# A change to a kernel

A Trainium2 kernel in raw Bass. Each change is traced through the code before it is run; then its result is given, and at the end why.

## The inputs

From the reference program:

~~~python
kernel_name = 'mk_adj_preln_d4_adj_r2_98d958'
~~~

The reference program's inputs, by name, type and shape:

~~~text
x: float32 [5120, 64]
adj: float32 [5120, 5120]
L0_gnn_W_u: float32 [64, 64]
L0_gnn_diag_u: float32 [2048]
L0_gnn_par_u: float32 [2]
L0_gnn_W_i: float32 [64, 64]
L0_gnn_diag_i: float32 [3072]
L0_gnn_par_i: float32 [2]
L0_gnn_ln_gamma: float32 [64]
L0_gnn_ln_beta: float32 [64]
L2_gnn_weights: float32 [4, 64, 64]
L2_gnn_bias: float32 [64]
L3_gnn_W: float32 [64, 64]
L3_gnn_b: float32 [64]
~~~

## The kernel

This version passes the check below. Parts that the changes do not touch are left out, as marked.

~~~python
import concourse.bass as bass
from concourse import mybir
from contextlib import ExitStack
import numpy as np
F32 = mybir.dt.float32
ALU = mybir.AluOpType
ACT = mybir.ActivationFunctionType
AX = mybir.AxisListType
P = 128
N = 5120
D = 64
U = 2048
B = 512
# ... lines 14 to 24 stand in the diff
EPS = 1e-5
RD = SUB * D
class Chain:
    def __init__(self, eng, sem):
        self.eng, self.sem, self.n = eng, sem, 0
# ... lines 30 to 33 left out
WEIGH = [5, None, None, 4, None]
# ... lines 35 to 37 left out
class Plan:
    def __init__(self):
        self.tiles = []
        self.step_tile = []
        self.rows = []
# ... lines 43 to 49 left out
        turns = set()
        covered = {(0, m): set() for m in range(NB)}
        for p in range(PASSES):
# ... lines 53 to 63 left out
            for m, k in seq:
                while ready[p, k] > len(self.step_tile) or \
                        left[m] == 1 and WEIGH[p] and len(self.step_tile) + WEIGH[p] in turns:
                    self.step_tile.append(None)
                step, n = len(self.step_tile), len(self.tiles)
                diagonal = k == m and left[m] == 1 and m != order[-1]
                fed = step + READY[p] if diagonal and p + 1 < PASSES else ready.get((p + 1, k), 1 << 30)
                dual = p + 1 < PASSES and fed <= step + LAG
                self.step_tile.append(n)
                self.tiles.append((p, m, k, dual))
                self.first_own.setdefault((p, m), n)
                self.last_own[p, m] = n
                if dual:
                    covered[p + 1, m].add(k)
                    self.duals_in.setdefault(max(step, fed), []).append(n)
                left[m] -= 1
                if left[m] == 0:
                    if WEIGH[p]:
                        turns.add(step + WEIGH[p])
                    self.row_no[p, m] = len(self.rows)
                    self.end_step[p, m] = step
                    self.ended.setdefault(step, []).append(len(self.rows))
                    self.rows.append((p, m))
# ... lines 87 to 90 left out
        turns = sorted((self.end_step[p, m] + WEIGH[p], self.row_no[p, m]) for (p, m) in self.rows if WEIGH[p])
        self.weigh_no = {r: q for q, (_, r) in enumerate(turns)}
        self.own_no, self.dual_no, count = {}, {}, 0
        last_dual_step = {}
        for s, n in enumerate(self.step_tile):
            if n is not None:
                count += 1
                self.own_no[n] = count
            for n in self.duals_in.get(s, []):
                count += 1
                self.dual_no[n] = count
                p, m, k, _ = self.tiles[n]
# ... lines 103 to 107 left out
        events = sorted((self.end_step[p, m] + d, -d, self.row_no[p, m], j)
                        for (p, m) in self.rows for j, d in enumerate(MAKE[p]))
        self.made_no = {(r, j): i + 1 for i, (_, _, r, j) in enumerate(events)}
        self.part_saved_in = {}
        for i, row in enumerate(self.dual_rows):
# ... lines 113 to 115 left out
    def bank(self, r):
        i = r - NB * (PASSES - 1)
        return r % OWN_BANKS if i < 0 else [1, 2, 0, 3, 4][i % (OWN_BANKS + DUAL_BANKS)]
    def used_no(self, n):
        return self.dual_no.get(n, self.own_no[n])
    def rows_at(self, step, delay, *passes):
        return [r for r in self.ended.get(step - delay, []) if self.rows[r][0] in passes]
    def turns_at(self, step, delay=0):
        return [r for r, (p, m) in enumerate(self.rows) if WEIGH[p] and self.end_step[p, m] + WEIGH[p] == step - delay]
def gnn_stack(nc, x_d, adj_d, wu_d, du_d, pu_d, wi_d, di_d, pi_d, gam_d, bet_d, w2_d, b2_d, w3_d, b3_d, out_d):
    plan = Plan()
    ctx = ExitStack()
    with ctx:
        def sb(name, shape, dt=F32, stack=ctx):
# ... lines 130 to 142 stand in the diff
        total = sb("total", [P, NT])
        rstd = sb("rstd", [P, NT])
        minus_half = sb("minus_half", [P, NT])
        gam = sb("gam", [P, D])
        bet = sb("bet", [P, D])
        b2 = sb("b2", [P, D])
        b3 = sb("b3", [P, D])
        w_in = sb("w_in", [D, 2, D])
        w0 = sb("w0", [D, D])
        fold_weigh = sb("fold_weigh", [P, 3, 2 * D])
        w3 = sb("w3", [D, D])
# ... lines 154 to 178 stand in the diff
        stored = [sem(f"stored{s}") for s in range(STAGED)]
# ... lines 180 to 189 stand in the diff
        t_done = sem("t_done")
        t_copied = sem("t_copied")
        t_turned = sem("t_turned")
        t_ready = sem("t_ready")
# ... lines 194 to 199 left out
        ego_copied = sem("ego_copied")
# ... lines 201 to 208 left out
        rows_ready = sem("rows_ready")
# ... lines 210 to 213 left out
        x_ready = sem("x_ready")
        deg_ready = sem("deg_ready")
        dis_ready = sem("dis_ready")
        out_ready = sem("out_ready")
# ... lines 218 to 227 stand in the diff
        LN_START = [("start", m) for m in range(NB)]
        LN_H = [x for i in range(NB + 3) for x in ((("h", i),) if i < NB else ()) + ((("x", i - 3),) if i >= 3 else ())]
        LN_PASS = [(p, m) for p, m in plan.rows if p in (0, 3)]
        LN_NO = {x: i for i, x in enumerate(LN_START + LN_H + LN_PASS)}
        CENTRED_NO = {x: i for i, x in enumerate([x for x in LN_START + LN_H + LN_PASS if x[0] != "h"])}
# ... lines 233 to 247 stand in the diff
            return v[:, :].unsqueeze(1).broadcast_to(row_shape)
# ... lines 249 to 320 stand in the diff
                    if m >= 1:
                        pe.wait_ge(ego_copied, m)
                    for a in range(SUB):
                        last = nc.tensor.transpose(ego_turning[:, a * P:(a + 1) * P], S[:, m * SUB + a, :], ident[:, :])
                    last.then_inc(ego_turned, 1)
# ... lines 326 to 332 stand in the diff
                    for a in range(SUB):
                        last = nc.tensor.matmul(ego_product[:, a, :], ego_t[r % 2][0:D, a * P:(a + 1) * P],
                                                w_in[:, 0 if r * B < U else 1, :], start=True, stop=True)
                    last.then_inc(ego_mult, 1)
# ... lines 337 to 354 stand in the diff
                if i < NB:
                    pe.wait_ge(h_added, TOTAL_TILES - NB + i + 1)
                    if i >= 2:
                        pe.wait_ge(squared, LN_NO["h", i - 2] + 1)
                    for a in range(SUB):
                        last = nc.tensor.matmul(aux[i % 2][:, a * D:(a + 1) * D], h_acc[:, i, a * P:(a + 1) * P],
                                                fold_centred[:, :], start=True, stop=True)
                    last.then_inc(h_rows, 1)
                if i == NB:
                    pe.wait_ge(squared, LN_NO["h", NB - 1] + 1)
# ... lines 365 to 394 stand in the diff
                else:
                    pe.wait_ge(rows_ready, features_made(plan.row_no[p - 1, k], len(MAKE[p - 1]) - 1))
            for s in range(N_STEPS):
                if NB - 1 + s < END_STAGES:
                    end_of_layer(NB - 1 + s)
                n = plan.step_tile[s]
                if n is not None:
                    p, m, k, dual = plan.tiles[n]
                    pe.wait_ge(whole_in[slot(n)], 16 * (n // SLOTS + 1))
                    features_wait(p, k)
                    first, last_one = plan.first_own[p, m] == n, plan.last_own[p, m] == n
                    number = NB * p + (m if p % 2 == 0 else NB - 1 - m)
                    if first:
                        before = [r for r in range(number) if plan.bank(r) == plan.bank(number)]
                        if before:
                            pe.wait_ge(y_saved, before[-1] + 1)
                        elif plan.bank(number) >= OWN_BANKS:
                            pe.wait_ge(part_saved, len(plan.dual_rows))
                    multiply(FEATURES[p][:, of(k)], whole[slot(n)], own_bank[plan.bank(number)], first, last_one) \
                        .then_inc(multiplied, 1)
                for r in plan.rows_at(s, 1, *range(PASSES)):
                    pe.wait_ge(y_saved, r + 1)
                    p = plan.rows[r][0]
# ... lines 418 to 421 left out
                    for a in range(SUB):
                        turned_y = y_sb[r % 2][:, a * P:(a + 1) * P]
                        if p in (1, 2, 3):
                            last = nc.tensor.matmul(y_wide[:, a, :], turned_y, fold_weigh[:, p - 1, :], start=True, stop=True)
                        else:
                            last = nc.tensor.transpose(y_wide[:, a, :], turned_y, ident[:, :])
                    last.then_inc(y_rows, 1)
                for r in plan.turns_at(s):
                    q, (p, m) = plan.weigh_no[r], plan.rows[r]
                    pe.wait_ge(rows_ready, features_made(r, 0))
                    if q >= 1:
                        pe.wait_ge(feat_copied, q)
                    for a in range(SUB):
                        last = nc.tensor.transpose(aux[1][0:D, a * P:(a + 1) * P], SOURCE[p][:, m * SUB + a, :], ident[:, :])
                    last.then_inc(feat_turned, 1)
                for r in plan.turns_at(s, 1):
                    q, (p, m) = plan.weigh_no[r], plan.rows[r]
# ... lines 439 to 443 left out
                    for a in range(SUB):
                        last = nc.tensor.matmul(weighed[:, a, :], feat_t[q % 2][:, a * P:(a + 1) * P], WEIGHTS[p][:, :],
                                                start=True, stop=True)
                    last.then_inc(feat_mult, 1)
                for n in plan.duals_in.get(s, []):
                    p, m, k, _ = plan.tiles[n]
# ... lines 450 to 452 left out
                    first, last_one = plan.first_dual[row] == n, plan.last_dual[row] == n
                    if first and i >= 2:
                        pe.wait_ge(part_saved, i - 1)
                    multiply(FEATURES[p + 1][:, of(k)], whole[slot(n)], dual_bank[i % 2], first, last_one) \
                        .then_inc(multiplied, 1)
        @block.scalar
        def _(act):
            def square(row, v, out):
                if row[0] == "h":
                    act.wait_ge(h_rows, row[1] + 1)
                else:
                    act.wait_ge(centred, CENTRED_NO[row] + 1)
                nc.scalar.activation(out, v, ACT.Square).then_inc(squared, 1)
            def copy_ego(m):
# ... lines 467 to 502 stand in the diff
                    nc.scalar.activation(E[:, of(i), :], aux_rows[i % 2], ACT.Copy)
                    if i >= 2:
                        act.wait_ge(var_ready, LN_NO["h", i - 2] + 1)
                    square(("h", i), aux_rows[i % 2], sq[i % 2][:, :, :])
                if 0 <= i - 3 < NB:
# ... lines 508 to 529 stand in the diff
                for i in plan.part_saved_in.get(s, []):
                    p, m = plan.dual_rows[i]
                    act.wait_ge(multiplied, plan.dual_no[plan.last_dual[p, m]])
# ... lines 533 to 539 stand in the diff
                    if q >= 2:
                        act.wait_ge(feat_mult, q - 1)
                    nc.scalar.activation(feat_t[q % 2][:, :], aux[1][0:D, :], ACT.Copy).then_inc(feat_copied, 1)
                for r in plan.rows_at(s, 4, 4):
                    p, m = plan.rows[r]
# ... lines 545 to 550 left out
        def _(dve):
            chain = Chain(dve, dve_step)
            stt = nc.vector.scalar_tensor_tensor
            def centre(row, v, m, out):
                chain.step(nc.vector.tensor_reduce(total[:, of(m)], v, AX.X, ALU.add))
                stt(out, over_features(total[:, of(m)]), -1.0 / D, v, ALU.mult, ALU.add).then_inc(centred, 1)
            def variance(row, squares, m):
                dve.wait_ge(squared, LN_NO[row] + 1)
                chain.step(nc.vector.tensor_reduce(rstd[:, of(m)], squares, AX.X, ALU.add))
                nc.vector.tensor_scalar(rstd[:, of(m)], rstd[:, of(m)], 1.0 / D, EPS, ALU.mult, ALU.add).then_inc(var_ready, 1)
            def relu_norm(row, c, m, out):
                dve.wait_ge(pow_ready, LN_NO[row] + 1)
                return stt(out, c, 0.0, over_features(rstd[:, of(m)]), ALU.max, ALU.mult)
            def sum_rows(g, m):
# ... lines 565 to 573 stand in the diff
                    variance(("start", i - 1), sq[(i - 1) % 2][:, :, :], i - 1)
                if 0 <= i - 2 < NB:
# ... lines 576 to 584 stand in the diff
                    m = i - 4
# ... lines 586 to 593 stand in the diff
                    ins = nc.vector.tensor_copy(h_acc[:, m, :], acc[m % 2][:, :])
                else:
                    ins = nc.vector.tensor_tensor(h_acc[:, m, :], acc[m % 2][:, :], h_acc[:, m, :], ALU.add)
                ins.then_inc(h_added, 1)
            def end_of_layer(i):
                if 0 <= i - 1 < NB:
                    variance(("h", i - 1), sq[(i - 1) % 2][:, :, :], i - 1)
                if 0 <= i - 2 < NB:
                    m = i - 2
# ... lines 603 to 609 stand in the diff
            def group(g, followed=True):
                for m in range(NB):
# ... lines 612 to 628 stand in the diff
                if NB - 1 + s < END_STAGES:
                    end_of_layer(NB - 1 + s)
                for r in plan.rows_at(s, MAKE[3][1], 3):
                    p, m = plan.rows[r]
                    dve.wait_ge(feat_mult, plan.weigh_no[r] + 1)
                    g = F[:, of(m), :]
                    nc.vector.tensor_tensor(g, weighed, over_nodes(b3), ALU.add).then_inc(mult_read, 1)
                    dve.wait_ge(mult_read, plan.weigh_no[r] + 1)
                    dve.wait_ge(dis_ready, 1)
# ... lines 638 to 644 stand in the diff
                    p, m = plan.rows[r]
                    if p == 0:
                        dve.wait_ge(feat_mult, plan.weigh_no[r] + 1)
                        nc.vector.tensor_tensor(X[:, of(m), :], weighed, X[:, of(m), :], ALU.add).then_inc(mult_read, 1)
# ... lines 649 to 655 stand in the diff
                for r in plan.rows_at(s, 2, *range(PASSES)):
                    p, m = plan.rows[r]
                    dve.wait_ge(y_rows, r + 1)
                    if p == 0:
                        x = X[:, of(m), :]
# ... lines 661 to 667 stand in the diff
                    elif p == 2:
                        v = E[:, of(m), :]
                        stt(v, y_part, 2.0, v, ALU.mult, ALU.subtract).then_inc(rows_ready, 1)
                        nc.vector.tensor_tensor(X[:, of(m), :], y_weighed, X[:, of(m), :], ALU.add).then_inc(y_read, 1)
# ... lines 672 to 681 stand in the diff
                        chain.step(stt(o, o, 0.0, over_features(dis[:, of(m)]), ALU.max, ALU.mult))
                        if i >= 2:
                            dve.wait_ge(out_stored[i % 2], 16 * (i // 2))
                        nc.vector.tensor_tensor(out_rows[i % 2][:, :, :], o, X[:, of(m), :], ALU.add).then_inc(out_ready, 1)
                for r in plan.rows_at(s, 1, *range(PASSES)):
                    p, m = plan.rows[r]
# ... lines 688 to 690 left out
                    if (p, m) in DUAL_NO:
                        dve.wait_ge(part_saved, DUAL_NO[p, m] + 1)
                        ins = nc.vector.tensor_tensor(y_sb[r % 2][:, :], own_bank[plan.bank(r)], part[:, m, :], ALU.add)
                    else:
                        ins = nc.vector.tensor_copy(y_sb[r % 2][:, :], own_bank[plan.bank(r)])
                    ins.then_inc(y_saved, 1)
        @block.gpsimd
        def _(pool):
# ... lines 699 to 701 left out
            chain.step(op.memset(ident[:, :], 0.0))
            chain.step(op.memset(fold[:, :], 0.0))
            op.affine_select(out=ident[:, :], in_=ident[:, :], compare_op=ALU.not_equal, fill=1.0, base=0,
                             pattern=[[-1, P]], channel_multiplier=1).then_inc(made, 1)
            op.affine_select(out=fold[:, :], in_=fold[:, :], compare_op=ALU.not_equal, fill=1.0, base=0,
                             pattern=[[-1, D]], channel_multiplier=1).then_inc(made, 1)
            pool.wait_ge(made, 2)
            op.affine_select(out=fold[:, :], in_=fold[:, :], compare_op=ALU.not_equal, fill=1.0, base=-D,
                             pattern=[[-1, D]], channel_multiplier=1).then_inc(made, 1)
            pool.wait_ge(made, 3)
            op.tensor_scalar(fold_centred[:, :], fold[:, :], -1.0 / D, None, ALU.add).then_inc(made, 1)
            def raise_variances(rows):
                for row in rows:
                    pool.wait_ge(var_ready, LN_NO[row] + 1)
                    v = rstd[:, of(row[1])]
                    op.tensor_tensor(v, v, minus_half[:, 0:SUB], ALU.pow).then_inc(pow_ready, 1)
# ... lines 718 to 720 left out
            chain.step(op.tensor_tensor(X[:, :, :], X[:, :, :], R[:, :, :], ALU.add))
            chain.step(op.tensor_tensor(X[:, :, :], X[:, :, :], bet[:, :].unsqueeze(1).broadcast_to([P, NT, D]), ALU.add))
            chain.step(op.tensor_copy(fold_weigh[:, :, 0:D], fold[:, :].unsqueeze(1).broadcast_to([P, 3, D])))
# ... lines 724 to 728 left out
            for row in LN_H:
                raise_variances([row])
                if row[0] == "h":
                    m = row[1]
                    e, x = E[:, of(m), :], X[:, of(m), :]
                    pool.wait_ge(pow_ready, LN_NO[row] + 1)
                    chain.step(op.tensor_tensor(e, e, over_features(rstd[:, of(m)]), ALU.mult))
                    chain.step(op.tensor_tensor(e, e, over_nodes(gam), ALU.mult))
                    op.tensor_tensor(x, x, e, ALU.add).then_inc(x_ready, 1)
            pool.wait_ge(deg_ready, 1)
            chain.step(op.tensor_scalar(dis[:, :], dis[:, :], 1.0, None, ALU.add))
            chain.step(op.tensor_scalar(diag[:, :], dis[:, :], 0.0, None, ALU.is_equal))
# ... lines 741 to 743 left out
            op.tensor_tensor(dis[:, :], dis[:, :], diag[:, :], ALU.mult).then_inc(dis_ready, 1)
# ... lines 745 to 762 left out
~~~

## The check

Each version is built for the chip and then run in the instruction-level simulator with its race detector on. The run must end, and the outputs must be finite and agree with the reference within bounds. A version can fail by a data race, a semaphore race, a deadlock, NaN or inf, wrong values, a read of memory that it has not written, or a refusal by the build. The simulator fills memory that was never written with NaN and refuses most reads of bytes that still belong to an earlier tile. The race detector takes semaphore waits and drains, with what follows from them, as order. Queue order serves between TensorE's matmuls and transposes, except in the row-tile case below; on another engine it does not order a compute instruction's write after an earlier compute instruction's read, whatever the distance. It also counts as data races, when nothing orders them, two engines on one PSUM bank and 32-partition quadrant, reads included; two matmuls from different row tiles of one tiling mode into one bank and quadrant; and two Pool instructions in which different Q7 cores both read or both write the same 16 partitions, the cores being counted from each operand's start partition. A wait on an engine's compute instruction covers its earlier compute instructions. Most reads of SBUF or PSUM bytes last written under another tensor's name are refused, padding included.

## Change 1, to the kernel above

~~~diff
--- before.py
+++ after.py
@@ -14,11 +14,19 @@
 SUB = B // P
 NB = N // B
 NT = N // P
-HALVES = 2
-HS = SUB // HALVES
+CHUNKS = 6
+GW = CHUNKS * P
+NG = -(-N // GW)
+CHUNKS_LAST = NT - (NG - 1) * CHUNKS
+TURN_BANKS = 3
+TURN_EARLY = {7: 0, 9: 1}
+SUMS_AHEAD = 4
+X_PARTS = [(0, 2), (2, 5), (5, 10)]
 PASSES = 5
-STAGED = 5
-SLOTS = STAGED + NB
+STAGED = 2
+EARLY_SLOTS = 2
+LATE_SLOTS = 3
+SLOTS = EARLY_SLOTS + NB + LATE_SLOTS
 LAG = 7
 OWN_BANKS = 3
 DUAL_BANKS = 2
@@ -130,13 +138,14 @@
             return stack.enter_context(nc.sbuf_tensor(name, shape, dt))
         def sem(name):
             return ctx.enter_context(nc.semaphore(name))
-        adj_t = nc.dram_tensor("adj_t", (NB, NB, P, SUB, B), F32, kind="Internal").ap()
-        whole = [sb(f"whole{s}", [P, SUB, B]) for s in range(STAGED)]
+        adj_t = nc.dram_tensor("adj_t", (NB, P, NG, CHUNKS * B), F32, kind="Internal").ap()
+        staged = sb("staged", [P, STAGED * CHUNKS * B])
         X = sb("X", [P, NT, D])
         E = sb("E", [P, NT, D])
         R = sb("R", [P, NT, D])
-        t_cur = sb("t_cur", [P, SUB, D])
-        deg_part = sb("deg_part", [P, NT, NB])
+        t_cur = sb("t_cur", [P, CHUNKS, D])
+        t_t = sb("t_t", [P, GW])
+        deg_part = sb("deg_part", [P, NT, NG])
         dis = sb("dis", [P, NT])
         diag = sb("diag", [P, NT])
         par = sb("par", [P, 4])
@@ -154,25 +163,35 @@
         ident = sb("ident", [P, P])
         fold = sb("fold", [P, D])
         fold_centred = sb("fold_centred", [P, D])
-        cen = [sb(f"cen{i}", [P, SUB, D]) for i in range(2)]
+        cen = [t_t[:, i * RD:(i + 1) * RD].rearrange("p (a d) -> p a d", d=D) for i in range(2)]
         sq = [sb(f"sq{i}", [P, SUB, D]) for i in range(2)]
         with ExitStack() as early:
-            raw = sb("raw", [P, NB, SUB, B], F32, early)
-            h_acc = sb("h_acc", [P, NB, B], F32, early)
-            S = sb("S", [P, NT, D], F32, early)
-            ego_t = [sb(f"ego_t{i}", [P, B], F32, early) for i in range(2)]
-        whole += [sb(f"whole{STAGED + j}", [P, SUB, B]) for j in range(NB)]
-        part = sb("part", [P, NB, B])
+            raw_flat = sb("raw", [P, NB * SUB * GW], F32, early)
+            h_flat = sb("h_acc", [P, NB * B], F32, early)
+        raw = raw_flat[:, :].rearrange("p (m a k) -> p m a k", m=NB, a=SUB)
+        raw_last = raw_flat[:, 0:NB * SUB * CHUNKS_LAST * P].rearrange("p (m a k) -> p m a k", m=NB, a=SUB)
+        h_acc = h_flat[:, :].rearrange("p (m n) -> p m n", m=NB)
+        S = h_flat[:, 0:NT * D].rearrange("p (t d) -> p t d", d=D)
+        ego_t = [h_flat[0:D, NT * D + i * B:NT * D + (i + 1) * B] for i in range(2)]
+        diag_rows = h_flat[0:NT, NT * D + 2 * B:NT * D + 2 * B + P]
+        over_last = [sb(f"over_last{j}", [P, SUB, B]) for j in range(NB)]
+        over_wide = [sb(f"over_wide{j}", [P, SUB, B]) for j in range(EARLY_SLOTS)]
         F = sb("F", [P, NT, D])
         y_sb = [sb(f"y_sb{i}", [P, B]) for i in range(2)]
         feat_t = [sb(f"feat_t{i}", [D, B]) for i in range(2)]
+        part = sb("part", [P, NB, B])
+        over_staged = [staged[:, j * SUB * B:(j + 1) * SUB * B].rearrange("p (a n) -> p a n", n=B)
+                       for j in range(LATE_SLOTS)]
+        whole = [w[:, :, :] for w in over_wide + over_last] + over_staged
         out_rows = sq
-        turned = [ctx.enter_context(nc.psum_tensor(f"turned{h}", [P, HS, B], F32)) for h in range(HALVES)]
+        turned = [ctx.enter_context(nc.psum_tensor(f"turned{i}", [P, B], F32)) for i in range(TURN_BANKS)]
         acc = [ctx.enter_context(nc.psum_tensor(f"acc{i}", [P, B], F32)) for i in range(2)]
-        aux = [ctx.enter_context(nc.psum_tensor(f"aux{i}", [P, B], F32)) for i in range(2)]
-        dual_bank = [turned[1][:, 0, :], turned[1][:, 1, :]]
-        own_bank = [acc[0][:, :], acc[1][:, :], turned[0][:, 0, :]] + dual_bank
-        weighed = turned[0][:, 1, 0:RD].rearrange("p (a d) -> p a d", d=D)
+        t_acc = ctx.enter_context(nc.psum_tensor("t_acc", [P, 2, B], F32))
+        t_rows = ctx.enter_context(nc.psum_tensor("t_rows", [P, B], F32))
+        aux = [t_acc[:, 0, :], t_rows[:, :]]
+        dual_bank = [turned[1][:, :], turned[2][:, :]]
+        own_bank = [acc[0][:, :], acc[1][:, :], turned[0][:, :]] + dual_bank
+        weighed = t_acc[:, 1, 0:RD].rearrange("p (a d) -> p a d", d=D)
         aux_rows = [a[:, 0:RD].rearrange("p (a d) -> p a d", d=D) for a in aux]
         raw_in = [sem(f"raw_in{s}") for s in range(NB)]
         whole_in = [sem(f"whole_in{s}") for s in range(SLOTS)]
@@ -180,10 +199,13 @@
         early_in = sem("early_in")
         late_in = sem("late_in")
         weights_ready = sem("weights_ready")
-        x_in = sem("x_in")
+        x_in = [sem(f"x_in{i}") for i in range(len(X_PARTS))]
+        diag_in = sem("diag_in")
+        diag_turned = sem("diag_turned")
+        diag_ready = sem("diag_ready")
         made = sem("made")
-        half_turned = sem("half_turned")
-        half_copied = sem("half_copied")
+        chunk_turned = sem("chunk_turned")
+        chunk_copied = sem("chunk_copied")
         used = sem("used")
         deg_summed = sem("deg_summed")
         h_added = sem("h_added")
@@ -218,10 +240,11 @@
         out_stored = [sem(f"out_stored{i}") for i in range(2)]
         dve_step = sem("dve_step")
         pool_step = sem("pool_step")
-        adj_v = adj_d.rearrange("(m a p) (g k) -> p m a g k", a=SUB, p=P, k=B)
+        adj_v = adj_d.rearrange("(m a p) k -> p m a k", a=SUB, p=P)
+        adj_wide = adj_d[:, 0:(NG - 1) * GW].rearrange("(m a p) (g k) -> p m a g k", a=SUB, p=P, k=GW)
         x_v = x_d.rearrange("(t p) d -> p t d", p=P)
         out_v = out_d.rearrange("(m a p) d -> p m a d", a=SUB, p=P)
-        adj_t_v = adj_t.rearrange("m k p a n -> p m k (a n)")
+        adj_t_v = adj_t.rearrange("m p g n -> m p (g n)")
         WEIGHTS = {0: w0, 3: w3}
         SOURCE = {0: E, 3: R}
         FEATURES = [R, E, F, E, F]
@@ -233,15 +256,24 @@
         def features_made(r, j):
             return NB + plan.made_no[r, j]
         def slot(n):
-            return (STAGED + n) % SLOTS
+            return n % SLOTS
+        def chunks(g):
+            return CHUNKS_LAST if isinstance(g, int) and g == NG - 1 else CHUNKS
+        def chunk_no(g, m, c):
+            return g * (NB * CHUNKS) + (m * chunks(g) + c)
+        def raw_of(g, m):
+            return raw_last[:, m] if isinstance(g, int) and g == NG - 1 else raw[:, m]
+        def staged_of(m):
+            return staged[:, (m % STAGED) * CHUNKS * B:(m % STAGED + 1) * CHUNKS * B]
+        def stores_before(g, m):
+            return g * (16 * NB // STAGED) + 16 * (m // STAGED)
         def of(m):
             return slice(m * SUB, (m + 1) * SUB)
         row_shape = [P, SUB, D]
         y_wide = aux[0][:, :].rearrange("p (a c) -> p a c", c=2 * D)
         y_part, y_weighed = y_wide[:, :, 0:D], y_wide[:, :, D:2 * D]
-        ego_turning = turned[0][0:D, 0, :]
-        ego_product = turned[1][:, 0, 0:RD].rearrange("p (a d) -> p a d", d=D)
-        t_t = ego_t[0]
+        ego_turning = acc[0][0:D, :]
+        ego_product = acc[1][:, 0:RD].rearrange("p (a d) -> p a d", d=D)
         def over_features(v):
             return v.unsqueeze(2).broadcast_to(row_shape)
         def over_nodes(v):
@@ -249,72 +281,101 @@
         N_STEPS = plan.steps
         END_STAGES = NB + 7
         DUAL_NO = {row: i for i, row in enumerate(plan.dual_rows)}
-        TOTAL_TILES = NB * NB
+        TOTAL_TILES = NG * NB
         block = ctx.enter_context(nc.Block())
         @block.sync
         def _(sp):
-            sp.dma_start(X[:, :, :], x_v).then_inc(x_in, 16)
-            for dst, src in ((diag[:, 0:U // P], du_d.rearrange("(t p) -> p t", p=P)),
-                             (diag[:, U // P:NT], di_d.rearrange("(t p) -> p t", p=P)),
-                             (par[:, 0:2], pu_d.partition_broadcast(P)), (par[:, 2:4], pi_d.partition_broadcast(P)),
-                             (w_in[:, 0, :], wu_d), (w_in[:, 1, :], wi_d)):
-                sp.dma_start(dst, src, allow_slow_non_contiguous=True).then_inc(early_in, 16)
-            for m in range(NB):
-                sp.dma_start(raw[:, m], adj_v[:, m, :, 0, :]).then_inc(raw_in[m], 16)
+            def load_x(i):
+                t = slice(X_PARTS[i][0] * SUB, X_PARTS[i][1] * SUB)
+                sp.dma_start(X[:, t, :], x_v[:, t, :]).then_inc(x_in[i], 16)
+            def load_first(m):
+                sp.dma_start(raw[:, m], adj_v[:, m, :, 0:GW]).then_inc(raw_in[m], 16)
+            load_x(0)
+            sp.dma_start(diag_rows[0:U // P, :], du_d.rearrange("(t p) -> t p", p=P)).then_inc(diag_in, 16)
+            sp.dma_start(diag_rows[U // P:NT, :], di_d.rearrange("(t p) -> t p", p=P)).then_inc(diag_in, 16)
+            sp.dma_start(w_in[:, 0, :], wu_d).then_inc(early_in, 16)
+            sp.dma_start(w_in[:, 1, :], wi_d).then_inc(early_in, 16)
+            load_x(1)
+            load_first(0)
+            load_x(2)
+            for m in range(1, NB):
+                load_first(m)
             def store(g, m):
-                sp.wait_ge(half_copied, g * (NB * 2) + (2 * m + 2))
-                src = whole[m % STAGED][:, :, :].rearrange("p a n -> p (a n)")
-                dst = adj_t_v[:, m, g] if isinstance(g, int) else \
-                    adj_t_v[:, m, bass.ds(g, 1), :].rearrange("p g n -> p (g n)")
-                sp.dma_start(dst, src).then_inc(stored[m % STAGED], 16)
+                sp.wait_ge(chunk_copied, chunk_no(g, m, chunks(g)))
+                width = chunks(g) * B
+                dst = adj_t[m, :, g, 0:width] if isinstance(g, int) else \
+                    adj_t[m, :, bass.ds(g, 1), :].rearrange("p g n -> p (g n)")
+                sp.dma_start(dst, staged_of(m)[:, 0:width]).then_inc(stored[m % STAGED], 16)
             def load_next(g, m):
-                sp.wait_ge(half_turned, g * (NB * 2) + (2 * m + 2))
-                src = adj_v[:, m, :, g + 1, :] if isinstance(g, int) else \
-                    adj_v[:, m, :, bass.ds(g + 1, 1), :].rearrange("p a g k -> p a (g k)")
-                sp.dma_start(raw[:, m], src).then_inc(raw_in[m], 16)
+                sp.wait_ge(chunk_turned, chunk_no(g, m, chunks(g)))
+                sp.wait_ge(deg_summed, g * NB + (m + 1))
+                width = chunks(g + 1) * P if isinstance(g, int) else GW
+                src = adj_v[:, m, :, (g + 1) * GW:(g + 1) * GW + width] if isinstance(g, int) else \
+                    adj_wide[:, m, :, bass.ds(g + 1, 1), :].rearrange("p a g k -> p a (g k)")
+                sp.dma_start(raw_of(g + 1, m), src).then_inc(raw_in[m], 16)
             def load_turned(n):
                 p, m, k, dual = plan.tiles[n]
-                sp.dma_start(whole[slot(n)][:, :, :].rearrange("p a n -> p (a n)"), adj_t_v[:, m, k]) \
+                sp.dma_start(whole[slot(n)].rearrange("p a n -> p (a n)"), adj_t_v[m, :, k * SUB * B:(k + 1) * SUB * B]) \
                     .then_inc(whole_in[slot(n)], 16)
             def group(g):
                 for m in range(NB):
                     load_next(g, m)
                     store(g, m)
+            def first_load(n):
+                p, m, k, dual = plan.tiles[n]
+                g = ((k + 1) * SUB - 1) // CHUNKS
+                sp.wait_ge(stored[m % STAGED], stores_before(g, m) + 16)
+                load_turned(n)
             group(0)
-            with sp.Fori(1, NB - 1) as g:
+            with sp.Fori(1, NG - 2) as g:
                 group(g)
+            group(NG - 2)
+            for n in range(EARLY_SLOTS):
+                first_load(n)
             for j in range(NB):
-                store(NB - 1, j)
-                sp.wait_ge(half_turned, (NB - 1) * (NB * 2) + (2 * j + 2))
-                sp.wait_ge(deg_summed, (NB - 1) * NB + j + 1)
-                p, m, k, dual = plan.tiles[j]
-                sp.wait_ge(stored[m % STAGED], 16 * (2 * k + m // STAGED + 1))
-                load_turned(j)
+                store(NG - 1, j)
+                sp.wait_ge(chunk_turned, chunk_no(NG - 1, j, CHUNKS_LAST))
+                sp.wait_ge(deg_summed, (NG - 1) * NB + j + 1)
+                first_load(EARLY_SLOTS + j)
             for s in range(STAGED):
                 sp.wait_ge(stored[s], 16 * TOTAL_TILES // STAGED)
-            for n in range(NB, len(plan.tiles)):
-                if n < SLOTS:
-                    sp.wait_ge(used, TOTAL_TILES - SLOTS + n + 1)
-                else:
+            sp.wait_ge(used, TOTAL_TILES)
+            for n in range(EARLY_SLOTS + NB, len(plan.tiles)):
+                if n >= SLOTS:
                     sp.wait_ge(multiplied, plan.used_no(n - SLOTS))
                 load_turned(n)
         @block.tensor
         def _(pe):
-            def multiply(v, tile, bank, start, stop):
-                for i in range(SUB):
+            def multiply(v, tile, bank, start, stop, count=SUB):
+                for i in range(count):
                     half = slice((i % 2) * D, (i % 2 + 1) * D)
                     last = nc.tensor.matmul(bank[half, :], v[:, i, :], tile[:, i, :],
-                                            start=start and i < 2, stop=stop and i >= SUB - 2)
+                                            start=start and i < 2, stop=stop and i >= count - 2)
                 return last
             def products_for_t(g, m):
                 pe.wait_ge(raw_in[m], g * 16 + 16)
-                for a in range(SUB):
-                    half = slice((a % 2) * D, (a % 2 + 1) * D)
-                    last = nc.tensor.matmul(aux[0][half, :], E[:, m * SUB + a, :], raw[:, m, a, :],
-                                            start=(m == 0 and a < 2), stop=(m == NB - 1 and a >= SUB - 2))
+                columns = chunks(g) * P // 2
+                for pair in range(0, SUB, 2):
+                    for h in range(2):
+                        for a in (pair, pair + 1):
+                            half = slice((a % 2) * D, (a % 2 + 1) * D)
+                            last = nc.tensor.matmul(t_acc[half, h, 0:columns], E[:, m * SUB + a, :],
+                                                    raw_of(g, m)[:, a, h * columns:(h + 1) * columns],
+                                                    start=(m == 0 and a < 2), stop=(m == NB - 1 and a >= SUB - 2))
                 if m == NB - 1:
                     last.then_inc(t_done, 1)
+            def turn_chunk(g, m, c):
+                q = chunk_no(g, m, c)
+                if not isinstance(g, int) or q >= TURN_BANKS:
+                    pe.wait_ge(chunk_copied, q - (TURN_BANKS - 1))
+                bank = turned[(m * chunks(g) + c) % TURN_BANKS]
+                for a in range(SUB):
+                    last = nc.tensor.transpose(bank[:, a * P:(a + 1) * P], raw_of(g, m)[:, a, c * P:(c + 1) * P],
+                                               ident[:, :])
+                last.then_inc(chunk_turned, 1)
             pe.wait_ge(made, 4)
+            pe.wait_ge(diag_in, 16 * 2)
+            nc.tensor.transpose(t_rows[:, 0:NT], diag_rows, ident[0:NT, 0:NT]).then_inc(diag_turned, 1)
             for m in range(NB + 2):
                 if m < NB:
                     pe.wait_ge(ego_ready, m + 1)
@@ -326,7 +387,7 @@
                 if 1 <= m <= NB:
                     r = m - 1
                     if r == 0:
-                        pe.wait_ge(early_in, 16 * 6)
+                        pe.wait_ge(early_in, 16 * 4)
                     pe.wait_ge(ego_copied, r + 1)
                     if r >= 1:
                         pe.wait_ge(e_ready, r)
@@ -337,18 +398,13 @@
                 if m >= 2:
                     pe.wait_ge(e_ready, m - 1)
                     products_for_t(0, m - 2)
-            def turn_half(g, m, h):
-                if not (isinstance(g, int) and g * NB + m == 0):
-                    pe.wait_ge(half_copied, g * (NB * 2) + (2 * m + h - 1))
-                for b in range(HS):
-                    for a in range(SUB):
-                        last = nc.tensor.transpose(turned[h][:, b, a * P:(a + 1) * P],
-                                                   raw[:, m % NB, a, (h * HS + b) * P:(h * HS + b + 1) * P], ident[:, :])
-                last.then_inc(half_turned, 1)
+                if m in TURN_EARLY:
+                    for c in range(CHUNKS):
+                        turn_chunk(0, TURN_EARLY[m], c)
             def turn_t(g):
                 pe.wait_ge(t_copied, g + 1)
-                for b in range(SUB):
-                    last = nc.tensor.matmul(aux[1][:, b * D:(b + 1) * D], t_t[:, b * P:(b + 1) * P], fold[:, :],
+                for b in range(chunks(g)):
+                    last = nc.tensor.matmul(t_rows[:, b * D:(b + 1) * D], t_t[:, b * P:(b + 1) * P], fold[:, :],
                                             start=True, stop=True)
                 last.then_inc(t_turned, 1)
             def end_of_layer(i):
@@ -365,30 +421,33 @@
             def group(g, followed=True):
                 first = isinstance(g, int) and g == 0
                 for m in range(NB):
-                    if m + 1 < NB or followed:
-                        pe.wait_ge(deg_summed, g * NB + (m + 2))
-                        turn_half(g, m + 1, 0)
-                        if m == 0:
-                            turn_t(g)
-                        turn_half(g, m + 1, 1)
+                    following = (g, m + 1) if m + 1 < NB else (g + 1, 0)
+                    turns = (m + 1 < NB or followed) and not (first and m == 0)
+                    if turns:
+                        for c in range(TURN_BANKS):
+                            turn_chunk(*following, c)
+                    if m == 0:
+                        turn_t(g)
+                    if turns:
+                        for c in range(TURN_BANKS, chunks(following[0])):
+                            turn_chunk(*following, c)
                     if m == 0:
                         pe.wait_ge(t_ready, g + 1)
-                    pe.wait_ge(half_copied, g * (NB * 2) + (2 * m + 2))
+                    pe.wait_ge(chunk_copied, chunk_no(g, m, chunks(g)))
                     if not (first and m < 2):
                         pe.wait_ge(h_added, g * NB + (m - 1))
-                    multiply(t_cur, whole[m % STAGED], acc[m % 2][:, :], True, True).then_inc(used, 1)
+                    tile = staged_of(m).rearrange("p (a n) -> p a n", n=B)
+                    multiply(t_cur, tile, acc[m % 2][:, :], True, True, chunks(g)).then_inc(used, 1)
                     if followed:
                         products_for_t(g + 1, m)
                     elif m >= 1:
                         end_of_layer(m - 1)
             pe.wait_ge(e_ready, NB)
-            pe.wait_ge(deg_summed, 1)
-            for h in range(HALVES):
-                turn_half(0, 0, h)
             group(0)
-            with pe.Fori(1, NB - 1) as g:
+            with pe.Fori(1, NG - 2) as g:
                 group(g)
-            group(NB - 1, followed=False)
+            group(NG - 2)
+            group(NG - 1, followed=False)
             def features_wait(p, k):
                 if p == 0:
                     pe.wait_ge(rows_ready, k + 1)
@@ -467,36 +526,45 @@
                 act.wait_ge(ego_turned, m + 1)
                 if m >= 2:
                     act.wait_ge(ego_mult, m - 1)
-                nc.scalar.activation(ego_t[m % 2][0:D, :], ego_turning, ACT.Copy).then_inc(ego_copied, 1)
+                nc.scalar.activation(ego_t[m % 2], ego_turning, ACT.Copy).then_inc(ego_copied, 1)
+            def copy_turned(g, m, some):
+                for c in some:
+                    act.wait_ge(chunk_turned, chunk_no(g, m, c + 1))
+                    if c == 0 and not (isinstance(g, int) and g * NB + m < STAGED):
+                        act.wait_ge(stored[m % STAGED], stores_before(g, m))
+                        act.wait_ge(used, g * NB + (m - STAGED + 1))
+                    nc.scalar.activation(staged_of(m)[:, c * B:(c + 1) * B], turned[(m * chunks(g) + c) % TURN_BANKS][:, :],
+                                         ACT.Copy).then_inc(chunk_copied, 1)
+            for i, src in ((0, pu_d), (2, pi_d)):
+                act.dma_start(par[:, i:i + 2], src.partition_broadcast(P)).then_inc(early_in, 16)
+            act.wait_ge(diag_turned, 1)
+            nc.scalar.activation(diag[:, :], t_rows[:, 0:NT], ACT.Copy).then_inc(diag_ready, 1)
             for m in range(NB + 2):
                 if m < NB:
                     square(("start", m), R[:, of(m), :], sq[m % 2][:, :, :])
                 if m >= 2:
                     copy_ego(m - 2)
+                if m - 2 in TURN_EARLY:
+                    copy_turned(0, TURN_EARLY[m - 2], range(CHUNKS))
             w123_v = w2_d[1:4].rearrange("k i o -> i k o")
             for dst, src in ((w3[:, :], w3_d), (w0[:, :], w2_d[0]),
                              (fold_weigh[0:D, :, D:2 * D], w123_v), (fold_weigh[D:2 * D, :, D:2 * D], w123_v),
                              (gam[:, :], gam_d.partition_broadcast(P)), (bet[:, :], bet_d.partition_broadcast(P)),
                              (b2[:, :], b2_d.partition_broadcast(P)), (b3[:, :], b3_d.partition_broadcast(P))):
                 act.dma_start(dst, src).then_inc(late_in, 16)
-            def copy_turned(g, m):
-                for h in range(HALVES):
-                    act.wait_ge(half_turned, g * (NB * 2) + (2 * m + h + 1))
-                    if h == 0 and not (isinstance(g, int) and g * NB + m < STAGED):
-                        act.wait_ge(stored[m % STAGED], g * (16 * NB // STAGED) + 16 * (m // STAGED))
-                        act.wait_ge(used, g * NB + (m - STAGED + 1))
-                    nc.scalar.activation(whole[m % STAGED][:, h * HS:(h + 1) * HS, :], turned[h][:, :, :],
-                                         ACT.Copy).then_inc(half_copied, 1)
             def copy_t(g):
                 act.wait_ge(t_done, g + 1)
                 if not isinstance(g, int) or g > 0:
                     act.wait_ge(t_turned, g)
-                nc.scalar.activation(t_t[:, :], aux[0][:, :], ACT.Copy).then_inc(t_copied, 1)
+                columns = chunks(g) * P // 2
+                nc.scalar.activation(t_t[:, 0:2 * columns].rearrange("p (h k) -> p h k", h=2), t_acc[:, :, 0:columns],
+                                     ACT.Copy).then_inc(t_copied, 1)
             def take_t(g):
                 act.wait_ge(t_turned, g + 1)
                 if not isinstance(g, int) or g > 0:
                     act.wait_ge(used, g * NB)
-                nc.scalar.activation(t_cur[:, :, :], aux_rows[1], ACT.Copy).then_inc(t_ready, 1)
+                rows = t_rows[:, 0:chunks(g) * D].rearrange("p (a d) -> p a d", d=D)
+                nc.scalar.activation(t_cur[:, 0:chunks(g), :], rows, ACT.Copy).then_inc(t_ready, 1)
             def end_of_layer(i):
                 if i < NB:
                     act.wait_ge(h_rows, i + 1)
@@ -508,22 +576,27 @@
                     m = i - 3
                     if m >= 2:
                         act.wait_ge(var_ready, LN_NO["x", m - 2] + 1)
-                    square(("x", m), E[:, of(m), :], cen[m % 2][:, :, :])
+                    square(("x", m), E[:, of(m), :], cen[m % 2])
             def group(g, followed=True):
-                take_t(g)
-                for m in range(1, NB + 1):
-                    if m < NB or followed:
-                        copy_turned(g, m)
-                    if not followed and m >= 2:
-                        end_of_layer(m - 2)
+                for m in range(NB):
+                    following = (g, m + 1) if m + 1 < NB else (g + 1, 0)
+                    turns = (m + 1 < NB or followed) and not (isinstance(g, int) and g == 0 and m == 0)
+                    if turns:
+                        copy_turned(*following, range(TURN_BANKS))
+                    if m == 0:
+                        take_t(g)
+                    if turns:
+                        copy_turned(*following, range(TURN_BANKS, chunks(following[0])))
+                    if not followed and m >= 1:
+                        end_of_layer(m - 1)
                 if followed:
                     copy_t(g + 1)
             copy_t(0)
-            copy_turned(0, 0)
             group(0)
-            with act.Fori(1, NB - 1) as g:
+            with act.Fori(1, NG - 2) as g:
                 group(g)
-            group(NB - 1, followed=False)
+            group(NG - 2)
+            group(NG - 1, followed=False)
             for s in range(N_STEPS):
                 if NB - 1 + s < END_STAGES:
                     end_of_layer(NB - 1 + s)
@@ -533,7 +606,7 @@
                     act.wait_ge(y_saved, plan.row_no[p - 1, m] + 1)
                     nc.scalar.activation(part[:, m, :], dual_bank[i % 2], ACT.Copy).then_inc(part_saved, 1)
                 for r in plan.rows_at(s, NORM[0], 0) + plan.rows_at(s, NORM[3], 3):
-                    square(plan.rows[r], cen[r % 2][:, :, :], sq[r % 2][:, :, :])
+                    square(plan.rows[r], cen[r % 2], sq[r % 2][:, :, :])
                 for r in plan.turns_at(s, 2):
                     q = plan.weigh_no[r]
                     act.wait_ge(feat_turned, q + 1)
@@ -565,9 +638,11 @@
                 dve.wait_ge(raw_in[m], g * 16 + 16)
                 out = deg_part[:, of(m), g] if isinstance(g, int) else \
                     deg_part[:, of(m), bass.ds(g, 1)].rearrange("p a g -> p (a g)")
-                nc.vector.tensor_reduce(out, raw[:, m], AX.X, ALU.add).then_inc(deg_summed, 1)
-            dve.wait_ge(x_in, 16)
+                nc.vector.tensor_reduce(out, raw_of(g, m), AX.X, ALU.add).then_inc(deg_summed, 1)
             for i in range(NB + 4):
+                for j, (first, _) in enumerate(X_PARTS):
+                    if i == first:
+                        dve.wait_ge(x_in[j], 16)
                 if i < NB:
                     centre(("start", i), X[:, of(i), :], i, R[:, of(i), :])
                 if 0 <= i - 1 < NB:
@@ -576,9 +651,10 @@
                     m = i - 2
                     chain.step(relu_norm(("start", m), R[:, of(m), :], m, R[:, of(m), :]))
                     if m == 0:
-                        dve.wait_ge(early_in, 16 * 6)
+                        dve.wait_ge(early_in, 16 * 4)
                         chain.step(nc.vector.tensor_tensor(par[:, 0:1], par[:, 0:1], par[:, 1:2], ALU.mult))
                         chain.step(nc.vector.tensor_tensor(par[:, 2:3], par[:, 2:3], par[:, 3:4], ALU.mult))
+                        dve.wait_ge(diag_ready, 1)
                     nc.vector.tensor_tensor(S[:, of(m), :], R[:, of(m), :], over_features(diag[:, of(m)]),
                                             ALU.mult).then_inc(ego_ready, 1)
                 if 0 <= i - 4 < NB:
@@ -586,8 +662,8 @@
                     dve.wait_ge(ego_mult, m + 1)
                     stt(E[:, of(m), :], ego_product, par[:, 0:1] if m * B < U else par[:, 2:3], R[:, of(m), :],
                         ALU.mult, ALU.add).then_inc(e_ready, 1)
-                    if m < NB - 1:
-                        sum_rows(0, m)
+            for m in range(SUMS_AHEAD):
+                sum_rows(0, m)
             def add_h(g, m):
                 dve.wait_ge(used, g * NB + (m + 1))
                 if isinstance(g, int) and g == 0:
@@ -603,7 +679,7 @@
                     dve.wait_ge(x_ready, m + 1)
                     centre(("x", m), X[:, of(m), :], m, E[:, of(m), :])
                 if 0 <= i - 4 < NB:
-                    variance(("x", i - 4), cen[(i - 4) % 2][:, :, :], i - 4)
+                    variance(("x", i - 4), cen[(i - 4) % 2], i - 4)
                 if 0 <= i - 5 < NB:
                     m = i - 5
                     relu_norm(("x", m), E[:, of(m), :], m, R[:, of(m), :]).then_inc(rows_ready, 1)
@@ -612,17 +688,21 @@
                     if m == 0 and not (isinstance(g, int) and g == 0):
                         dve.wait_ge(h_added, g * NB)
                     add_h(g, m)
-                    if m == 0:
+                    if isinstance(g, int) and g == 0:
+                        if SUMS_AHEAD + m < NB:
+                            sum_rows(0, SUMS_AHEAD + m)
+                    elif m == 0:
                         sum_rows(g, NB - 1)
-                    elif followed:
+                    if followed and m >= 1:
                         sum_rows(g + 1, m - 1)
                     if not followed and m >= 1:
                         end_of_layer(m - 1)
             group(0)
-            with dve.Fori(1, NB - 1) as g:
+            with dve.Fori(1, NG - 2) as g:
                 group(g)
+            group(NG - 2)
             dve.wait_ge(late_in, 16 * 8)
-            group(NB - 1, followed=False)
+            group(NG - 1, followed=False)
             dve.wait_ge(deg_summed, TOTAL_TILES)
             nc.vector.tensor_reduce(dis[:, :], deg_part[:, :, :], AX.X, ALU.add).then_inc(deg_ready, 1)
             for s in range(N_STEPS):
@@ -638,7 +718,7 @@
                     nc.vector.tensor_tensor(g, g, over_features(dis[:, of(m)]), ALU.mult).then_inc(rows_ready, 1)
                 for r in plan.rows_at(s, MAKE[3][0], 3):
                     p, m = plan.rows[r]
-                    relu_norm((p, m), cen[r % 2][:, :, :], m, R[:, of(m), :]).then_inc(rows_ready, 1)
+                    relu_norm((p, m), cen[r % 2], m, R[:, of(m), :]).then_inc(rows_ready, 1)
                 for r in plan.rows_at(s, NORM[3], 3):
                     variance(plan.rows[r], sq[r % 2][:, :, :], plan.rows[r][1])
                 for r in plan.turns_at(s, 2):
@@ -649,7 +729,7 @@
                         dve.wait_ge(mult_read, plan.weigh_no[r] + 1)
                 for r in plan.rows_at(s, MAKE[0][0], 0):
                     p, m = plan.rows[r]
-                    relu_norm((p, m), cen[r % 2][:, :, :], m, E[:, of(m), :]).then_inc(rows_ready, 1)
+                    relu_norm((p, m), cen[r % 2], m, E[:, of(m), :]).then_inc(rows_ready, 1)
                     chain.step(nc.vector.tensor_tensor(X[:, of(m), :], X[:, of(m), :], over_nodes(b2), ALU.add))
                 for r in plan.rows_at(s, NORM[0], 0):
                     variance(plan.rows[r], sq[r % 2][:, :, :], plan.rows[r][1])
@@ -661,7 +741,7 @@
                         chain.step(nc.vector.tensor_tensor(x, y_part, x, ALU.add))
                         nc.vector.tensor_tensor(x, y_weighed, x, ALU.add).then_inc(y_read, 1)
                         dve.wait_ge(y_read, r + 1)
-                        centre((p, m), x, m, cen[r % 2][:, :, :])
+                        centre((p, m), x, m, cen[r % 2])
                     elif p == 1:
                         nc.vector.tensor_copy(F[:, of(m), :], y_part).then_inc(rows_ready, 1)
                         nc.vector.tensor_tensor(X[:, of(m), :], y_weighed, X[:, of(m), :], ALU.add).then_inc(y_read, 1)
@@ -672,10 +752,10 @@
                     elif p == 3:
                         nc.vector.tensor_tensor(X[:, of(m), :], y_weighed, X[:, of(m), :], ALU.add).then_inc(y_read, 1)
                         dve.wait_ge(y_read, r + 1)
-                        centre((p, m), X[:, of(m), :], m, cen[r % 2][:, :, :])
+                        centre((p, m), X[:, of(m), :], m, cen[r % 2])
                     else:
                         i = r - 4 * NB
-                        o = cen[r % 2][:, :, :]
+                        o = cen[r % 2]
                         chain.step(nc.vector.tensor_tensor(o, y_part, F[:, of(m), :], ALU.add))
                         nc.vector.tensor_tensor(o, y_weighed, o, ALU.add).then_inc(y_read, 1)
                         dve.wait_ge(y_read, r + 1)
~~~

### Trace

1. Hunks in order.
 - Constants: CHUNKS=6, GW=768, NG=ceil(5120/768)=7, NT=40, CHUNKS_LAST=40-36=4, TURN_BANKS=3, STAGED=2, SLOTS=2+10+3=15 (as before).
 - DRAM: adj_t relaid. SBUF: `staged` [P, 6144], `t_t` [P,768], `cen` as views of `t_t`, `raw_flat`, `h_flat` with S, ego_t and diag_rows as views; `over_*` tiles, `part` moved, `whole` rebuilt.
 - PSUM: turned 3 banks, acc 2, t_acc 2, t_rows 1.
 - Semaphores: x_in list, diag_*, chunk_*.
 - SP, PE, ACT, DVE loops regrouped by 7 groups of 10 row blocks.

2. PSUM count: 3+2+2+1 = 8 banks. `weighed` is t_acc[:,1], aux[0] is t_acc[:,0], aux[1] is t_rows. This fits 8 banks exactly.

3. SBUF per partition. Early: raw 10·4·768·4 = 122880 bytes; h_flat 5120·4 = 20480; total 143360. Late, over the same place: over_last 10·8192 = 81920, over_wide 2·8192 = 16384, F 10240, y_sb 4096, feat_t 4096, part 20480; total 137216, less than early. Persistent: staged 24576; X, E, R 30720; t_cur 1536; t_t 3072; deg_part 40·7·4 = 1120; sq 2048; fold_weigh 1536; ident 512; other parameters near 3 KiB. The sum is about 143360+24576+30720+1536+3072+1120+2048+1536+512+3000 = 211480, against about 208 KiB = 212992. This is within 5 KiB, so it needs bytes.
 Small ones: dis, diag, total, rstd, minus_half 5·160 = 800; par 16; gam, bet, b2, b3 4·256 = 1024; w_in 512; w0 256; w3 256; fold, fold_centred 512. Sum 3376. Exact: 143360+24576=167936; +30720=198656; +1536=200192; +3072=203264; +1120=204384; +2048=206432; +1536=207968; +512=208480; +3376=211856. The limit is about 212,800, so about 950 bytes remain. Old total: whole 5·8192 = 40960, raw 81920, h_acc 20480, S 10240, ego_t 4096 early (116736) versus late 10·8192+20480+10240+4096+4096 = 120832; persistent 40960+30720+1024+1600+cen 2048+sq 2048+1536+512+3376 = 83824; 204656. The new one is larger but inside, unless padding takes the remaining bytes, about 950. Only `par` (16 bytes) and similar are small; padding of a few to 32 bytes is harmless.

4. Overlap of late tiles with early bytes. over_last j spans 8192j..8192j+8191, j up to 9, ending at 81920. raw_last occupies NB·SUB·512·4 = 81920 bytes, 8192 per m, so over_last[j] overlies exactly raw_last m=j. over_wide covers 81920..98304, which is in raw but beyond raw_last. Are the wide bytes free when `first_load(0)` runs? It runs after SP's `group(NG-2)`, whose `load_next(5,m)` waited chunk_turned for (5,m) and deg_summed 5·10+m+1, for every m. PE's products_for_t(5,m) preceded turning of (5,m)? products for g+1 at m occur in PE group g, after turns of m+1 of group g; turning of (5,m) comes in group 5 (m>=1) or at the end of group 4 for m=0. In group 4 at m=9: turns (5,0), then later products_for_t(5,9); products_for_t(5,0) was at m=0 of group 4. So products (5,m) precede turn (5,m) in PE order for every m. PE order lets the waits on chunk_turned cover them.

5. But raw_last m overlies wide raw of other m. The last-group load (6,m) writes bytes 8192m..; wide m' occupies 12288m'. Load (6,m) covers wide m' = floor(8192m/12288).. up to floor((8192m+8191)/12288): m=1 → bytes 8192..16383 → wide 0 and 1; m=2 → 16384..24575 → wide 1; m=9 → 73728..81919 → 6. All are at most m, all released by waits of load_next(5,m) (cumulative counters). m=0 covers wide 0. Good. Does the reader of raw wide from products (5,m) precede? As in step 4, yes. Is the name a matter? raw and raw_last are one tensor, raw_flat.

6. chunk_no check: g·60 + m·chunks + c. For g=6: 360+4m+c. Turn order on PE: (0,0),(0,1) early; group 0 m=0 turns none; m=1 turns (0,2)... m=9 turns (1,0). Does g=0 (0,1) come from TURN_EARLY {7:0, 9:1}: yes. Counter at (5,9,5) is 359, then 360 for (6,0,0). `following=(g+1,0)` in group(5), with g int so chunks(6)=4; good. In the Fori, g ranges 1..4, followed g+1 ≤5 wide. Good: Fori(1,5) excludes 5, then group(5), group(6). In Fori with a register g, g+1 expression is not an int → chunks=6.
 Bank: (m·chunks+c)%3; across groups 60%3=0, so bank = q%3, and for g=6, 360%3=0, (4m+c)%3 = q%3. Wait chunk_copied ≥ q-2: chunk q-3 copied. Good. Total = 400.

7. Deadlock check in PE: at m, with turns of following c 0..2, then 3..5 which wait copies 0..2 of the following. ACT's copy_turned for following at c=0 waits stored ≥ stores_before and used ≥ g·10+m-1. For following (g,m+1): used ≥ 10g+m+1-2+1 = 10g+m, i.e. multiplies through (g,m-1). PE has issued that already before m's turns. Stored: stores_before(g,m+1) = 80g+16·floor((m+1)/2): the count of stores in that slot before it. Slots each hold 5 stores per group: 16·10/2=80. Good. SP store(g,m-1) comes after load_next(g,m-1)'s chunk_turned and load_next(g,m-2)... SP order: load_next(g,m) waits chunk_turned (g,m) and deg_summed 10g+m+1, store(g,m). For store (g,m-1) SP needs deg_summed(g,m-1).
 DVE: group g≥1: at m: add_h(g,m), waits used 10g+m+1; then m==0: sum_rows(g,9); m≥1: sum_rows(g+1,m-1). Order of sums: (g,9) at m=0 of group g, then (g+1,0..8) in m=1..9. So sums (g,0..8) come in group g-1. The sum (g+1,m-1) waits raw_in of load (g+1,m-1), whose load_next(g,m-1) waits chunk_turned (g,m-1) and deg_summed(g,m-1). For m-1=0..8 done. OK. load_next(g,9): sum (g,9) at m=0 of group g. Fine. raw_in (g,9): load_next(g-1,9) waits chunk_turned (g-1,9) and sum (g-1,9).
 Group 0: sums 0..3 ahead, then m: sum(0,4+m) for m<6, and for m≥1 sum_rows(1,m-1). Order: m=0: (0,4); m=1: (0,5),(1,0); m=2: (0,6),(1,1);... deg_summed is a counter: load_next(0,m) waits deg_summed ≥ m+1. With interleaved sums: sequence is (0,0..4),(0,5),(1,0),(0,6),(1,1),(0,7),(1,2),(0,8),(1,3),(0,9),(1,4), then (1,5)... Count for load_next(0,m): (0,5) is the 6th, fine; (0,6) is the 8th increment yet the wait for m=6 is ≥7, met by (1,0), the 7th.

8. Question: does load_next(0,6) then overwrite raw[6] before sum (0,6) has read it? SP waits chunk_turned ≥ 42 (turns of (0,6)) and deg_summed ≥ 7. The PE turns (0,6) in its group 0, m=5, after used through m=4. DVE at m=2 runs add_h(0,2) (used ≥3), then sum(0,6). In DVE order the wait value 7 is reached after (1,0) at m=1, so nothing by deg_summed alone orders sum (0,6) before. Two questions follow: which waits besides deg_summed lie before that DMA, and do they cover the sum?

9. Every other path into load_next(0,6):
 - PE turns (0,6) at its m=5, before that trip's own h_added wait. The last one before is at m=4: `pe.wait_ge(h_added, g * NB + (m - 1))` = 3, so add_h(0,2). DVE's `sum_rows(0, SUMS_AHEAD + m)` for m=2 stands after add_h(0,2), so it is not covered.
 - The turn's chunk_copied waits lead to ACT. Its waits there are chunk_turned and used ≥ 5 (PE) and stored (SP); none comes from DVE's sum.
 - products_for_t(1,4) waits raw_in[4] ≥ 32, a load behind deg_summed ≥ 5.
 - SP's earlier store(0,5) waits only chunk_copied.
 So the DMA write of raw[:,6] for g=1 and the tensor_reduce reading raw[:,6] for g=0 have no order. The same for m=7: sum (0,7) is the 10th increment against a wait for 8, and PE's h_added ≥ 4 stops before it. m=8: 12th against 9. m=9: 14th against 10. On a run DVE will usually be ahead, so the values may be right, but the detector goes by waits.

10. Could the count be mended by a different sequence? In group 0 the two calls in each trip m=1..5 alternate: (0,5),(1,0),(0,6),(1,1),(0,7),(1,2),(0,8),(1,3),(0,9),(1,4). The formula `g * NB + (m + 1)` assumes that all ten sums of g=0 come before any of g=1. By (1,5), the 16th, counts agree again, so load_next(1,m) is harmless: ≥ 16 implies all ten and (1,0..5), and for m=0, ≥ 11 is met by (0,7),(1,2)..., with (1,0) already inside. Later groups are in order.

11. Remaining places, briefly. Early turning: PE m=7 turns (0,0) and waits on ACT m=9, whose copy_ego(7) needs ego_turned 8, issued by PE in trip 7 before the turn; no cycle. (0,1) at m=9 against ACT m=11 closes the same way, copy_ego(9) needing ego_turned 10. The overlays in h_flat: add_h(0,0) waits used ≥ 1, which follows every PE read of S, ego_t and diag_rows. t_t's cen views are first written in the layer end, when turn_t(6) precedes PE's used counts that DVE waited on. diag: DVE waits diag_ready before S. t_acc columns 384 per bank hold within 512. Late slots over `staged`: SP waits used ≥ 70 and all stores.

12. Forecast: a data race on raw[:,6], between SP's group-1 load and DVE's group-0 row sum, is certain to lack an order on every schedule, since deg_summed ≥ 7 is reached by sum (1,0). No deadlock or space refusal ranks above it; the space margin of about 950 bytes is the next risk.

Verdict before the run: it fails with a data race (chance of passing: 8 in 100).

### Result

The version failed with a data race.

~~~text
RaceCondition: Single-core race (core 0)
WRITE(raw) without proper synchronization with prior op READ(raw) which is DVE instruction #83, but this WRITE is only synchronized with DVE instructions through #82. The current op is SDMA packets on HWDGE queue of SP (qSPDynamicHW) engines 0,1,2,3,4,5,6,7,8,9,10,11,12,13,14,15 (#29 on engine 0).
Prior Instruction I-7808 : DVE TensorReduce wait:S[raw_in6]>=16 out=[dt.float32@deg_part_set+168:[[280, 128], [7, 4]]] in=[dt.float32@raw_set+18432:[[30720, 128], [768, 4], [1, 768]]] op=AluOpType.add axis=AxisListType.X  update:S[deg_summed]++1
Current Instruction I-101 :  SP DMACopy wait:S[deg_summed]>=7 out=[dt.float32@raw_set+18432:[[30720, 128], [768, 4], [1, 768]]] in=[dt.float32@in_adj_dram_set+15729408:[[5120, 128], [655360, 4], [1, 768]]] queue=qSPDynamicHW mode=Copy oob_is_err=True cce_op=AluOpType.bypass single_packet=False ant_dge_precooked=True  update:S[raw_in6]+=16
~~~

## Trying a fix

Steps 8 to 10 already found this. The prior reader, DVE #83, is `sum_rows(0, 6)`; the current write, SP's I-101, waits `deg_summed` >= 7, which #82, `sum_rows(1, 0)`, supplies. The wait has to count interleaved group-1 sums: 8, 10, 12, 14 for m = 6 to 9.

~~~diff
--- before.py
+++ after.py
@@ -309,5 +309,6 @@
             def load_next(g, m):
                 sp.wait_ge(chunk_turned, chunk_no(g, m, chunks(g)))
-                sp.wait_ge(deg_summed, g * NB + (m + 1))
+                between = max(m - SUMS_AHEAD - 1, 0) if isinstance(g, int) and g == 0 else 0
+                sp.wait_ge(deg_summed, g * NB + (m + 1 + between))
                 width = chunks(g + 1) * P if isinstance(g, int) else GW
                 src = adj_v[:, m, :, (g + 1) * GW:(g + 1) * GW + width] if isinstance(g, int) else \
~~~

Each group-0 reload now waits for its own row sum; m below 6 keeps its count and the waits of later groups already cover their own sums. A larger wait could deadlock, but the interposed sums (1, 0) to (1, 3) need only loads issued earlier by SP, and sum (0, 9) needs `used` >= 6, which precedes the turn of (0, 9). Space is unchanged. A fault in the final overlays or `first_load` order, hidden by this early race, is the main remaining risk. Chance of passing: 77 in 100.

The patched version passed the check.

The run confirms that waits of 8, 10, 12 and 14 for blocks 6 to 9 close the race and bring no deadlock; it was not run on a chip. The patch cures the fault and asks for no more than each block's own sum. The cause's "which #82, `sum_rows(1, 0)`, supplies" is false: `add_h(0, 2)` stands between `sum_rows(1, 0)` and #83, so #82 is likely `add_h(0, 2)`.

## Why change 1 failed

Some wait on the way to a reload must be one that cannot be met until the earlier reader of those bytes, when it is on another engine, has finished. The rule comes from the message and from the check, which says that a wait on an engine's compute instruction covers its earlier compute instructions.

Before the change, group-0 sums ran in order and PE waited `deg_summed` before turning.

A chip would be exposed too: the Trainium skill's overview says engines run in parallel unless a semaphore orders them (not run).

The trace in hindsight. The forecast was right. Step 8 raised the deciding question, and step 9 closed the other paths, finding PE's `h_added` wait of 3, which stops at `add_h(0, 2)`; the message's "through #82" likely marks that instruction. The patched version passed with the counts of steps 7 and 9.

Step 3 left padding open over about 950 bytes; the build got past it, since the simulator ran. Step 9's remark that DVE "will usually be ahead" is a guess about timing.

To carry over. When a change interleaves increments of two groups on one counting semaphore, list the increments in issue order and check that each buffer's reload waits for at least the position of its own reader, or is ordered after that reader by another wait. Do not keep a formula that assumed the old order without this check.
